# A change to a kernel

A Trainium2 kernel in raw Bass. Each change is traced through the code before it is run; then its result is given, and at the end why.

## The inputs

From the reference program:

~~~python
kernel_name = 'mk_macaron_d2_jaxref_r8_7617b0'
~~~

The reference program's inputs, by name, type and shape:

~~~text
L0_attn_x: float32 [4, 1024, 256]
L0_attn_wq: float32 [256, 256]
L0_attn_wk: float32 [256, 256]
L0_attn_wv: float32 [256, 256]
L0_attn_wo: float32 [256, 256]
L0_ffn_wq_gate: int32 [704, 256]
L0_ffn_s_gate: float32 [704]
L0_ffn_wq_up: int32 [704, 256]
L0_ffn_s_up: float32 [704]
L0_ffn_wq_down: int32 [256, 704]
L0_ffn_s_down: float32 [256]
L1_attn_W_qkv: float32 [256, 768]
L1_attn_W_o: float32 [256, 256]
L1_ffn_w_norm: float32 [256]
L1_ffn_w_router: float32 [256, 32]
L1_ffn_w_gate: float32 [32, 256, 176]
L1_ffn_w_up: float32 [32, 256, 176]
L1_ffn_w_down: float32 [32, 176, 256]
L1_ffn_sw_gate: float32 [256, 704]
L1_ffn_sw_up: float32 [256, 704]
L1_ffn_sw_down: float32 [704, 256]
L1_ffn_w_shared_gate: float32 [256, 1]
~~~

## The kernel

This version passes the check below. Parts that the changes do not touch are left out, as marked.

~~~python
import itertools
from contextlib import ExitStack
import concourse.bass as bass
from concourse import mybir
import numpy as np
F32 = mybir.dt.float32
BF16 = mybir.dt.bfloat16
F16 = mybir.dt.float16
I32 = mybir.dt.int32
U32 = mybir.dt.uint32
ALU = mybir.AluOpType
ACT = mybir.ActivationFunctionType
AX = mybir.AxisListType
P = 128
B, T, D = 4, 1024, 256
NTOK = B * T
NT = NTOK // P
TPB = T // P
KC = D // P
NH, HD = 16, 16
FF = 704
FB = -(-FF // P)
NE, TOPK, CAP, EF = 32, 4, 128, 176
EH = EF // 2
DEEP = 4
CT = 4
NCH = NT // CT
CW = CT * P
SUMS = 16
TRASH = P
# ... lines 31 to 37 left out
START = 1
CONST = {}
_at = 0
for _name, _w in (("ident", P), ("tri", P), ("mask_qk", P), ("mask_kq", P), ("expert", NE),
                  ("iota", P), ("token_hi", NT), ("token_lo", NT), ("spare", 1), ("rows", NH * T // 2), ("turns", 2 * T)):
# ... lines 43 to 48 left out
def constants():
# ... lines 50 to 59 left out
    token = p[:, None] + P * np.arange(NT)[None, :]
# ... lines 61 to 66 left out
    for _ in range(3):
        part = (rest.view(np.uint32) & np.uint32(0xFFFF0000)).view(np.float32)
        parts.append(part)
# ... lines 70 to 72 left out
    rows[6:9] = np.repeat(P * (np.arange(TPB) - TPB // 2), P)
    rows[9:12] = np.tile(p, TPB)
# ... lines 75 to 85 left out
class Core:
    def __init__(self, nc, ctx, dram):
        self.nc, self.dram, self.sems = nc, dram, []
        def sb(name, shape, dt=F32):
            return ctx.enter_context(nc.sbuf_tensor(name, shape, dt))
        self.x = sb("x", [P, NT, D])
        self.mv = sb("mv", [P, NT, 2])
        self.rstd = sb("rstd", [P, NT])
# ... lines 94 to 99 stand in the diff
        self.cdT = ctx.enter_context(self.nc.sbuf_tensor("cdT", [P, FB, D], F16))
        self.hscale = ctx.enter_context(self.nc.sbuf_tensor("hscale", [P, FB, 2], F32))
        self.oscale = ctx.enter_context(self.nc.sbuf_tensor("oscale", [P, D], F32))
        self.wqkvT = ctx.enter_context(self.nc.sbuf_tensor("wqkvT", [P, KC, 3 * D], F32))
        self.woT = ctx.enter_context(self.nc.sbuf_tensor("woT", [P, KC, D], F32))
    def second_weights(self, ctx):
        self.wgT = ctx.enter_context(self.nc.sbuf_tensor("wgT", [P, KC, FF], F32))
        self.wuT = ctx.enter_context(self.nc.sbuf_tensor("wuT", [P, KC, FF], F32))
        self.wdT = ctx.enter_context(self.nc.sbuf_tensor("wdT", [P, FB, D], F32))
    def clear_semaphores(self):
# ... lines 110 to 125 stand in the diff
        core.sems.append(semaphore)
        return semaphore
    return sb, ps, sem
def prepare_phase(core):
    nc, dram = core.nc, core.dram
    with ExitStack() as ctx:
        sb, ps, sem = scope(core, ctx)
# ... lines 133 to 141 left out
        bn = sb("p_bn", [P, NT, 6])
# ... lines 143 to 147 left out
        r_in, scaled, bned = sem("p_r_in"), sem("p_scaled"), sem("p_bned")
        tp = [ps(f"p_tp{i}", [P, 4, P]) for i in range(4)]
        c_in, q_in, s_in, w_in, x_in = sem("p_c_in"), sem("p_q_in"), sem("p_s_in", 0), sem("p_w_in"), [sem(f"p_x_in{b}") for b in range(B)]
        deq, turned, kept, stat = sem("p_deq"), sem("p_turned"), sem("p_kept"), sem("p_stat")
        jobs = []
        for q, (src, dst) in enumerate(((fg, core.cgT), (fu, core.cuT))):
            for kc in range(KC):
                for j in range(FB):
                    jobs.append((src[0:hid(j), j, kc * P:(kc + 1) * P], hid(j), P,
                                 dst[:, kc, j * P:j * P + hid(j)]))
        for j in range(FB):
            for kc in range(KC):
                jobs.append((fd[:, kc, j * P:j * P + hid(j)], P, hid(j), core.cdT[0:hid(j), j, kc * P:(kc + 1) * P]))
        nq = len(jobs)
        for w in range(4):
            dst = core.wqkvT if w < 3 else core.woT
            off = w * D if w < 3 else 0
            for kc in range(KC):
                for m in range(KC):
                    jobs.append((wn[:, w, m, kc * P:(kc + 1) * P], P, P,
# ... lines 168 to 170 left out
        with nc.Block() as block:
# ... lines 172 to 192 left out
            def _(act):
                for b in range(B):
                    act.dma_start(core.x[:, b * TPB:(b + 1) * TPB, :],
# ... lines 196 to 203 left out
            def _(dve):
                nc.vector.memset(core.eps[:, 0:1], LN_EPS)
                nc.vector.memset(core.eps[:, 1:2], RMS_EPS)
                dve.wait_ge(c_in, START + 16)
                nc.vector.tensor_copy(core.ident_b[:], core.const("ident"))
                for t in range(NT):
                    if t % TPB == 0:
                        dve.wait_ge(x_in[t // TPB], START + 16)
                    nc.vector.bn_stats(bn[:, t, :], core.x[:, t, :]).then_inc(bned, 1)
# ... lines 213 to 241 left out
                nc.vector.reciprocal(inv[:], top[:]).then_inc(scaled, 1)
# ... lines 243 to 246 left out
                for t in range(NT):
                    dve.wait_ge(bned, START + t + 1)
                    nc.vector.bn_aggr(core.mv[:, t, :], bn[:, t, :])
# ... lines 250 to 264 left out
def ffn0_phase(core, tag):
    nc = core.nc
    with ExitStack() as ctx:
        sb, ps, sem = scope(core, ctx)
# ... lines 269 to 273 left out
        silu2_s = sem(tag + "silu2")
# ... lines 275 to 278 left out
        hh_ready, hl_ready, out_s = sem(tag + "hh_s"), sem(tag + "hl_s"), sem(tag + "out_s")
        bn = sb(tag + "bn", [P, CT, 6])
# ... lines 281 to 284 left out
        meaned = sem(tag + "meaned")
        tp = ps(tag + "tp", [P, 2, KC, 2 * P])
        gate = ps(tag + "gate", [P, 2, CW])
        up = ps(tag + "up", [P, 2, CW])
        down = ps(tag + "down", [P, 2, 512])
        root, scales = sem(tag + "root"), sem(tag + "scales")
        normed, turned, xh_ready, xT_ready = (sem(tag + n) for n in ("normed", "turned", "xh_ready", "xT_ready"))
        gu_ready, silu_ready, h_ready = sem(tag + "gu"), sem(tag + "silu_s"), sem(tag + "h")
        down_ready, x_done, stats = sem(tag + "down_s"), sem(tag + "x_done"), sem(tag + "stats")
        ident = core.const("ident")
        nc.all_engine_barrier()
        with nc.Block() as block:
            def every(eng, chunk):
                chunk(0, 0, 2)
                with eng.Fori(0, (NCH - 4) // 2) as it:
                    for n in range(2):
                        chunk(it * 2 + n + 1, 1 - n, 2)
                for c in range(NCH - 3, NCH):
                    chunk(c, c % 2, NCH - 1 - c)
            @block.tensor
            def _(pe):
# ... lines 306 to 315 left out
                def gate_up(c, s, j):
# ... lines 317 to 321 left out
                    for w, acc in ((core.cgT, gate), (core.cuT, up)):
                        for k in range(KC):
                            for part in (xh, xl):
                                last = nc.tensor.matmul(acc[0:r, j % 2, :], w[:, k, j * P:j * P + r], part[:, s, k, :],
# ... lines 326 to 346 left out
                for i in range(CT):
                    down_proj(NCH - 1, 1, i)
            @block.gpsimd
            def _(pool):
                def add(c, i):
                    t = c * CT + i
                    pool.wait_ge(out_s, START + t + 1)
                    nc.gpsimd.tensor_tensor(at(core.x, t), out[:, i % 2, :], at(core.x, t), ALU.add).then_inc(x_done, 1)
# ... lines 355 to 362 left out
                for i in range(CT):
                    add(NCH - 1, i)
            @block.scalar
            def _(act):
                nc.scalar.activation(core.rstd[:], core.mv[:, :, 1], ACT.Sqrt, bias=core.eps[:, 0:1]).then_inc(root, 1)
# ... lines 368 to 382 left out
                def chunk(c, s, ahead):
                    for j in range(FB):
                        tanh(c, j)
                        if j:
                            upper_part(c, s, j - 1)
                        if j == 3 and ahead:
                            keep_xT(c + 1, 1 - s)
# ... lines 390 to 395 stand in the diff
                nc.vector.reciprocal(core.rstd[:], core.rstd[:]).then_inc(scales, 1)
                dve.wait_ge(scales, START + 1)
                nc.vector.tensor_scalar(core.rstd[:], core.rstd[:], LIFT, None, ALU.mult).then_inc(scales, 1)
                dve.wait_ge(scales, START + 2)
                def means(c):
# ... lines 401 to 407 left out
                def normalise(c, i):
# ... lines 409 to 413 left out
                    nc.vector.tensor_scalar(xn[:, i, :], at(core.x, t), mean[:, i:i + 1],
                                            col(core.rstd, t), ALU.subtract, ALU.mult).then_inc(normed, 1)
# ... lines 416 to 430 left out
                def residual(c, i):
                    t = c * CT + i
                    dve.wait_ge(down_ready, START + t + 1)
                    dve.wait_ge(x_done, START + c * CT + max(i - 1, 0))
                    nc.vector.tensor_tensor(out[:, i % 2, :], down[:, i % 2, 0:D], core.oscale[:], ALU.mult).then_inc(out_s, 1)
                def statistics(c, i):
                    dve.wait_ge(scales, START + 1)
                    dve.wait_ge(x_done, START + c * CT + i + 1)
                    nc.vector.bn_stats(bn[:, i, :], at(core.x, c * CT + i)).then_inc(stats, 1)
                def aggregate(c):
                    dve.wait_ge(stats, START + c * (CT + 1) + CT)
                    nc.vector.memset(carrier[:], 0.0)
                    for i in range(CT):
                        last = nc.vector.bn_aggr(mv4[:, i, :], bn[:, i, :])
                    last.then_inc(stats, 1)
                    dve.wait_ge(stats, START + (c + 1) * (CT + 1))
                    nc.vector.tensor_copy(core.mv[:, bass.ds(c * CT, CT), :], mv4[:])
# ... lines 448 to 472 left out
                every(dve, chunk)
                for i in range(CT):
                    residual(NCH - 1, i)
                for i in range(CT):
                    statistics(NCH - 1, i)
# ... lines 478 to 483 stand in the diff
    VALS = 2
    XW = D + NE
    XG = 2 * DEEP
    ROWS = 4
    STEPS = 17
    LAG = 3
    acc = dram["acc"]
    slots = [(c, j) for c in range(NCH) for j in range(FB)] + [(NCH, j) for j in range(CT + 1)]
    FIRST = NS * FB + 3
# ... lines 493 to 506 stand in the diff
        return max((m for m in range(n) if acc_bank(m) == acc_bank(n)), default=-1)
# ... lines 508 to 514 stand in the diff
        silu2 = sb(tag + "silu2", [P, 2, CW])
        hT = sb(tag + "hT", [P, 2, FB, CW])
        wn = sb(tag + "wn", [P, KC])
        wr = sb(tag + "wr", [P, KC, NR])
        both = sb(tag + "both", [P, NT])
        keep = sb(tag + "keep", [P, NT])
        shift = sb(tag + "shift", [P, NT])
        tmp = sb(tag + "tmp", [P, NT])
        zero = sb(tag + "zero", [P, XW])
# ... lines 524 to 529 left out
        hgate = sb(tag + "hgate", [P, NT])
# ... lines 531 to 537 left out
        before_ = sb(tag + "before", [P, RT + 1, NE], BF16)
        pos = sb(tag + "pos", [P, RT, TOPK])
        vals = sb(tag + "vals", [P, NT, VALS], BF16)
# ... lines 541 to 545 left out
        wgu = sb(tag + "wgu", [P, DEEP, KC, 2 * EF])
        wd = sb(tag + "wd", [EH, DEEP, 2, D])
        xg = sb(tag + "xg", [P, XG, XW])
        xgT = sb(tag + "xgT", [P, 2, KC, P])
        e_silu = sb(tag + "e_silu", [P, 2, EF])
        e_silu2 = sb(tag + "e_silu2", [P, 2, EF])
# ... lines 552 to 558 stand in the diff
        ranks = bank[:, 5, 0:RT * NE].rearrange("p (i e) -> p i e", i=RT)
        table = bank[:, 7, 0:VALS * NE].rearrange("p (v e) -> p v e", v=VALS)
        e_dn, e_ht, e_gu, e_tp = bank[:, 5, 0:D], bank[0:EH, 1, 0:D], bank[:, 6, 0:2 * EF], bank[:, 7, 0:D]
        names = ("w_in s_in zeroed root1 root2 scales setup cleared normed turned xT_kept logit_s lg_kept shifted exp_s gated route "
                 "masked ranked ranks_used pos_s chosen marked spotted tabled index_s gu silu_s silu2_s h_s down_s scaled x_done "
                 "e_turned xgT_s e_gu_s e_silu_s e_silu2_s e_h_s h_turned hT_s dn_s y_s posted finished stats aggregated sent")
        (w_in, s_in, zeroed, root1, root2, scales, setup, cleared, normed, turned, xT_kept, logit_s, lg_kept, shifted, exp_s, gated, route,
         masked, ranked, ranks_used, pos_s, chosen, marked, spotted, tabled, index_s, gu_ready, silu_ready, silu2_s, h_ready, down_ready, scaled,
         x_done, e_turned, xgT_s, e_gu_s, e_silu_s, e_silu2_s, e_h_s, h_turned, hT_s, dn_s, y_s, posted, finished, stats, aggregated,
         sent) = (sem(tag + n) for n in names.split())
        xn_sent = [sem(f"{tag}xn_sent{s}") for s in range(2)]
        back = [sem(f"{tag}back{s}") for s in range(ROWS)]
        w_slot = [sem(f"{tag}w_slot{s}") for s in range(DEEP)]
        gathered = [sem(f"{tag}gathered{s}", 0) for s in range(XG)]
        added = sem(tag + "added", 0)
        ident = core.const("ident")
        nc.all_engine_barrier()
        with nc.Block() as block:
            @block.sync
            def _(sp):
# ... lines 579 to 600 left out
                def rows_of(tensor, q):
                    return tensor[q * CW:(q + 1) * CW, :].rearrange("(i p) d -> p i d", p=P)
                def fetch(q):
                    if q >= ROWS:
                        sp.wait_ge(finished, START + q - ROWS + 1)
# ... lines 606 to 613 stand in the diff
                    send_xn(r)
                for e in range(DEEP, NE):
                    weights(e)
                sp.wait_ge(added, 16 * NE)
                for q in range(ROWS):
                    fetch(q)
                for q in range(NCH):
                    if final:
                        sp.wait_ge(finished, START + q + 1)
                        sp.dma_start(rows_of(dram["out"], q), core.x[:, q * CT:(q + 1) * CT, :]).then_inc(sent, 16)
                    if q + ROWS < NCH:
                        fetch(q + ROWS)
                if final:
                    sp.wait_ge(sent, START + 16 * NCH)
            @block.gpsimd
            def _(pool):
                def gather(e):
                    s = e % XG
                    if e >= XG:
                        pool.wait_ge(y_s, START + e - XG + 1)
# ... lines 634 to 637 left out
                def add(e):
                    pool.wait_ge(y_s, START + e + 1)
                    if e:
                        pool.wait_ge(added, 16 * e)
                    pool.sem_inc(posted, 1)
# ... lines 643 to 649 stand in the diff
                for e in range(DEEP):
                    gather(e)
                for n in range(NE + LAG):
                    if n + DEEP < NE:
                        gather(n + DEEP)
                    if n >= LAG:
                        add(n - LAG)
                pool.wait_ge(added, 16 * NE)
            @block.tensor
            def _(pe):
                def turn(r, p):
                    q = r * (RT // 2) + p
# ... lines 662 to 668 stand in the diff
                    last.then_inc(turned, 1)
                def route_logits(r):
                    pe.wait_ge(xT_kept, START + (r + 1) * RT // 2)
                    if r:
                        pe.wait_ge(ranks_used, START + r)
                    for i in range(RT):
                        for k in range(KC):
                            last = nc.tensor.matmul(logits[:, i, :], xT[:, k, (r * RT + i) * P:(r * RT + i + 1) * P], wr[:, k, :],
                                                    start=(k == 0), stop=(k == KC - 1))
                    last.then_inc(logit_s, 1)
# ... lines 679 to 684 left out
                def enter(r, i):
                    pe.wait_ge(spotted, START + r * 2 + i // (RT // 2) + 1)
                    pe.wait_ge(marked, START + r + 1)
                    for k in range(TOPK):
                        last = nc.tensor.matmul(bank[:, 7, 0:VALS * NE], spots[:, i, k, :], marks[:, i, k].rearrange("p v e -> p (v e)"),
                                                start=(r == 0 and i == 0 and k == 0), stop=(r == NS - 1 and i == RT - 1 and k == TOPK - 1))
                    last.then_inc(tabled, 1)
                def gate_up(c, j):
                    n, r = c * FB + j, hid(j)
                    if prior(n) >= 0:
                        pe.wait_ge(h_ready, START + prior(n) + 1)
# ... lines 696 to 702 stand in the diff
                                                    start=(k == 0), stop=(k == KC - 1))
                    last.then_inc(gu_ready, 1)
                def down_proj(c, i):
                    t = c * CT + i
# ... lines 707 to 713 stand in the diff
                                                core.wdT[0:r, j, :], start=(j == 0), stop=(j == FB - 1))
                    last.then_inc(down_ready, 1)
                def expert_gate_up(e):
                    s = e % DEEP
                    pe.wait_ge(xgT_s, START + e + 1)
# ... lines 719 to 740 left out
                def expert_down(e):
                    pe.wait_ge(hT_s, START + e + 1)
                    if e:
                        pe.wait_ge(y_s, START + e)
# ... lines 745 to 753 left out
                    if n < NE:
                        expert_turn(n)
                    if 0 <= n - 3 < NE:
                        expert_down(n - 3)
                pe.wait_ge(s_in, START + 48)
# ... lines 759 to 771 stand in the diff
                    if j in (2, 3) and 0 < c < NS:
                        for i in range(RT // 2):
                            enter(c - 1, (j - 2) * (RT // 2) + i)
                    if j == 1 and c == NS:
                        for i in range(RT):
# ... lines 777 to 779 left out
                    if c < NS - 1 and j >= 2:
# ... lines 781 to 784 left out
            def _(act):
                nc.scalar.activation(core.rstd[:], core.mv[:, :, 1], ACT.Sqrt, bias=core.eps[:, 0:1]).then_inc(root1, 1)
                act.wait_ge(scales, START + 3)
                nc.scalar.activation(both[:], tmp[:], ACT.Sqrt, bias=core.eps[:, 1:2]).then_inc(root2, 1)
                act.wait_ge(s_in, START + 48)
# ... lines 790 to 796 stand in the diff
                def route_exps(r):
                    act.wait_ge(lg_kept, START + r + 1)
                    nc.scalar.activation(hgate[:, r * RT:(r + 1) * RT], lg[:, :, NE], ACT.Exp, scale=-1.0).then_inc(exp_s, 1)
                    act.wait_ge(shifted, START + r + 1)
                    nc.scalar.activation(prob[:], prob[:], ACT.Exp).then_inc(exp_s, 1)
                def tanh(c, j):
# ... lines 803 to 806 left out
                    nc.scalar.activation(silu[0:r, j % 2, :], bank[0:r, acc_bank(n), :], ACT.Tanh, scale=0.5).then_inc(silu_ready, 1)
                def scale_x(c, i):
                    t = c * CT + i
                    nc.scalar.activation(core.x[:, t, :], core.x[:, t, :], ACT.Identity, scale=keep[:, t:t + 1],
                                         bias=shift[:, t:t + 1]).then_inc(scaled, 1)
# ... lines 812 to 834 left out
                for c, j in slots:
                    if c < NCH:
                        tanh(c, j)
                    if j == 1 and c < NS:
                        route_exps(c)
                    if c == 0 and j == 0:
                        act.wait_ge(scales, START + 8)
                    if c < NCH and j >= 2:
                        act.wait_ge(normed, START + (c + 1) * CT)
                        scale_x(c, j - 2)
                    if c < NS - 1 and j >= 2:
# ... lines 846 to 851 stand in the diff
                def scale_step(instruction):
                    nonlocal steps
                    steps += 1
                    instruction.then_inc(scales, 1)
                    dve.wait_ge(scales, START + steps)
                dve.wait_ge(root1, START + 1)
                scale_step(nc.vector.reciprocal(core.rstd[:], core.rstd[:]))
                scale_step(nc.vector.tensor_tensor(tmp[:], core.rstd[:], core.mv[:, :, 1], ALU.mult))
                scale_step(nc.vector.tensor_tensor(tmp[:], tmp[:], core.rstd[:], ALU.mult))
# ... lines 861 to 864 left out
                scale_step(nc.vector.reciprocal(both[:], both[:]))
                scale_step(nc.vector.tensor_tensor(both[:], both[:], core.rstd[:], ALU.mult))
                def normalise(r, i):
# ... lines 868 to 871 left out
                    nc.vector.tensor_scalar(xn[:, r % 2, i, 0:D], core.x[:, t, :], core.mv[:, t, 0:1], both[:, t:t + 1],
                                            ALU.subtract, ALU.mult).then_inc(normed, 1)
                def hidden(c, j):
# ... lines 875 to 878 left out
                    nc.vector.scalar_tensor_tensor(out=silu2[0:r, j % 2, :], in0=silu[0:r, j % 2, :], scalar=1.0,
                                                   in1=bank[0:r, acc_bank(n), :], op0=ALU.add, op1=ALU.mult).then_inc(silu2_s, 1)
                    dve.wait_ge(silu2_s, START + n + 1)
                    nc.vector.tensor_tensor(hT[0:r, c % 2, j, :], silu2[0:r, j % 2, :], bank[0:r, 2 + acc_bank(n), :], ALU.mult).then_inc(h_ready, 1)
                def residual(c, i):
# ... lines 884 to 886 left out
                    nc.vector.scalar_tensor_tensor(out=core.x[:, t, :], in0=bank[:, down_bank(c, i), 0:D], scalar=hgate[:, t:t + 1],
                                                   in1=core.x[:, t, :], op0=ALU.mult, op1=ALU.add).then_inc(x_done, 1)
# ... lines 889 to 894 left out
                def shift_logits(r):
# ... lines 896 to 901 left out
                    nc.vector.tensor_tensor(prob[:], lg[:, :, 0:NE], spread(lmax[:], 2, NE), ALU.subtract).then_inc(shifted, 1)
                def choose(r):
# ... lines 904 to 907 left out
                    link(r, nc.vector.reciprocal(total[:], total[:]))
                    link(r, nc.vector.tensor_tensor(prob[:], prob[:], spread(total[:], 2, NE), ALU.mult))
# ... lines 910 to 913 left out
                    nc.vector.reciprocal(mine, mine)
# ... lines 915 to 918 left out
                def count_experts(r):
                    link(r, nc.vector.tensor_copy(topf[:], topi[:, :, 0:TOPK]))
                    expert = spread(spread(core.const("expert"), 1, TOPK), 1, RT)
                    link(r, nc.vector.tensor_tensor(hot[:], expert, spread(topf[:], 3, NE), ALU.is_equal))
# ... lines 923 to 930 left out
                def locate(r):
                    dve.wait_ge(ranked, START + r + 1)
                    nc.vector.tensor_tensor(hotr[:], hot[:], spread(ranks, 2, TOPK), ALU.mult).then_inc(ranks_used, 1)
                    if r:
                        dve.wait_ge(tabled, START + r * RT)
                    own = spread(vals[:, r * RT:(r + 1) * RT, :], 3, NE)
                    for k in range(TOPK):
                        last = nc.vector.tensor_tensor(marks[:, :, k], spread(hot[:, :, k, :], 2, VALS), own, ALU.mult)
# ... lines 939 to 941 left out
                def spot(r, half):
# ... lines 943 to 945 left out
                    for i in range(half * (RT // 2), (half + 1) * (RT // 2)):
                        last = nc.vector.tensor_tensor(spots[:, i], spread(core.const("iota"), 1, TOPK), spread(pos[:, i, :], 2, CAP),
                                                       ALU.is_equal)
                    last.then_inc(spotted, 1)
                def list_experts():
                    dve.wait_ge(tabled, START + NS * RT)
# ... lines 952 to 958 left out
                def expert_step(n):
# ... lines 960 to 968 left out
                    e = n - LAG
                    if 0 <= e < NE:
                        dve.wait_ge(dn_s, START + e + 1)
                        if e > 1:
                            dve.wait_ge(added, 16 * (e - 1))
                        nc.vector.tensor_scalar(ys[:, e % 2, :], e_dn, xg[:, e % XG, D + e:D + e + 1], 0.25, ALU.mult, ALU.mult).then_inc(y_s, 1)
                def finish(q):
                    tiles = core.x[:, q * CT:(q + 1) * CT, :]
# ... lines 977 to 983 stand in the diff
                        last.then_inc(stats, 1)
                for i in range(RT):
                    normalise(0, i)
                nc.vector.memset(zero[:], 0.0).then_inc(cleared, 1)
                scale_step(nc.vector.tensor_scalar(keep[:], core.rstd[:], 0.5, 1.0, ALU.mult, ALU.add))
                scale_step(nc.vector.tensor_tensor(shift[:], core.rstd[:], core.mv[:, :, 0], ALU.mult))
# ... lines 990 to 993 left out
                for c, j in slots:
                    if c < NCH:
# ... lines 996 to 998 left out
                    if c < NS:
# ... lines 1000 to 1009 left out
                    if c < NS - 1 and 1 <= j <= 4:
                        for i in range(2):
                            normalise(c + 1, 2 * (j - 1) + i)
                    if 0 < c < NS and j in (0, 1):
                        spot(c - 1, j)
                    if c == NS - 1 and j == 5:
                        spot(c, 0)
                    if c == NS and j == 0:
                        spot(c - 1, 1)
                    if c == NS and j == 2:
                        list_experts()
                    for n in per_slot.get((c, j), ()):
                        expert_step(n)
# ... lines 1023 to 1030 stand in the diff
    shape = list(u.shape)
    shape[axis] = n
# ... lines 1033 to 1038 stand in the diff
    NG = NH // GH
    BG = B * NG
    HALF = 512
    QH = T // HALF
    KPH = HALF // P
    VS = HD + 1
    SB = 3
    NJ = 8
    units = [(h, kt, max(0, kt - KPH * h) * P if second else 0)
             for h in range(QH) for kt in range(KPH * (h + 1) if second else TPB)]
    U = len(units)
    chunks = [(j, qt, kh, min(HALF, (qt + 1) * P - kh * HALF) if second else HALF)
              for j in range(GH) for qt in range(TPB) for kh in range(2)
              if not second or (qt + 1) * P > kh * HALF]
# ... lines 1053 to 1070 left out
    for G in range(BG):
        b, g = G // NG, G % NG
        if g == 0:
# ... lines 1074 to 1077 left out
            if b + 1 < B:
                for k in range(4):
                    beside[G, 2 * k].append(("tokens", b + 1, k))
                    beside[unit_of("value", b + 1, k)].append(("value", b + 1, k))
                for n in range(NJ):
                    beside[unit_of("proj", b + 1, n)].append(("proj", b + 1, n))
# ... lines 1084 to 1088 left out
    order = opening + [x for G in range(BG) for u in range(U) for x in beside[G, u]] + closing
    place = {x: n for n, x in enumerate(order)}
    by_act = ("tokens", "proj", "value", "turn_o")
    n_act = list(itertools.accumulate(x[0] in by_act for x in order))
    def freed_at(x):
# ... lines 1094 to 1100 stand in the diff
        Z = sb(tag + "Z", [P, 2, HALF])
        R = sb(tag + "R", [P, HALF])
        parts = sb(tag + "parts", [P, 4, 3, HALF], BF16)
        QT = sb(tag + "QT", [WM, NH, T], BF16)
        KT = sb(tag + "KT", [WM, NH, T], BF16)
        V = sb(tag + "V", [P, TPB, NH, HD])
        Vg = sb(tag + "Vg", [P, NG, TPB, GH * VS + VW - VS])
        E = sb(tag + "E", [P, 2, GH, HALF])
        Ysb = sb(tag + "Ysb", [P, 2, HALF])
        rden = sb(tag + "rden", [P, 2, KPH, GH])
        mx = sb(tag + "mx", [P, GH, TPB, 2])
        m = sb(tag + "m", [P, GH, TPB])
        mrest = sb(tag + "mrest", [P, GH, TPB])
        mparts = sb(tag + "mparts", [P, GH, 3, TPB], BF16)
# ... lines 1115 to 1122 stand in the diff
            core.wqkvT = sb(tag + "wqkvT", [P, KC, 3 * D])
            core.woT = sb(tag + "woT", [P, KC, D])
        bank = ps(tag + "bank", [P, 8, HALF])
        ident, ident_b = core.const("ident"), core.ident_b
        names = ("w_in t_in root scales ones masked normed filled freed_dve freed_act shuffled roped roped_dve "
                 "high rest mid split_s parted parted_dve rows_in v_group m_step mT_kept m_rows scored exps pv y_kept y_step stats aggregated")
# ... lines 1129 to 1134 stand in the diff
            return (E[:, 0, n, :], E[:, 1, n, :]) if b == 0 and n < 4 else (Z[:, n % 2, :], R[:])
        def slot(x):
            return bank[:, 5 + place[x] % SB, :]
        nc.all_engine_barrier()
        with nc.Block() as block:
            @block.sync
            def _(sp):
# ... lines 1142 to 1144 left out
                if second:
# ... lines 1146 to 1171 left out
                def rows(G):
                    sp.wait_ge(mT_kept, START + G + 1)
                    for j in range(GH):
                        dst = QT[W:WM, G % NG * GH + j, :].rearrange("r (q c) -> r q c", c=P)
                        sp.dma_start(dst, mT[j * 3 * TPB:(j + 1) * 3 * TPB, :]).then_inc(m_rows, 16)
# ... lines 1177 to 1186 left out
                for b in range(1, B):
                    for n in range(NJ):
                        G, u = unit_of("proj", b, n)
                        todo.append((G * U + u + 4, write, (b, n)))
                    for g in range(NG):
                        G, u = unit_of("proj", b, 3 if g < 2 else 7)
                        todo.append((max(G * U + u + 5, ((b - 1) * NG + g + 1) * U), load, (b, g)))
                for _, step, which in sorted(todo, key=lambda x: x[0]):
                    step(*which)
            @block.gpsimd
            def _(pool):
                def split(b, n):
# ... lines 1199 to 1202 left out
                    if second:
# ... lines 1204 to 1232 left out
                if not second:
# ... lines 1234 to 1249 left out
            def _(pe):
                def fill(x):
# ... lines 1252 to 1255 left out
                    if kind == "chunk":
                        G, (j, qt, kh, w) = x[1] // C, chunks[x[1] % C]
                        b, h = G // NG, G % NG * GH + j
                        if x[1] == 0 and second:
# ... lines 1260 to 1263 left out
                        diag = second and qt * P < kh * HALF + w <= (qt + 1) * P
# ... lines 1265 to 1268 left out
                    elif kind == "turn_m":
                        pe.wait_ge(m_step, START + (x[1] + 1) * 5)
                        last = nc.tensor.transpose(out[0:GH * 3 * TPB].bitcast(BF16)[:, 0:P],
# ... lines 1272 to 1276 left out
                    elif kind == "tokens":
                        pe.wait_ge(normed, START + x[1] * TPB + 2 * x[2] + 2)
# ... lines 1279 to 1309 left out
                def score_pair(G, u, pair):
# ... lines 1311 to 1313 left out
                    for j in (2 * pair, 2 * pair + 1):
                        h = G % NG * GH + j
                        out = bank[:, j, c0:HALF]
                        diag = second and kt >= KPH * half
# ... lines 1318 to 1322 left out
                def pv_unit(G, u):
                    half, kt, c0 = units[u]
                    first, final = u == 0 or units[u - 1][0] != half, u == U - 1 or units[u + 1][0] != half
# ... lines 1326 to 1330 left out
                    for j in range(GH):
                        last = nc.tensor.matmul(bank[VW * j:VW * (j + 1), 4, c0:HALF], Vg[:, G % NG, kt, VS * j:VS * j + VW],
                                                E[:, u % 2, j, c0:HALF], start=first, stop=final, tile_position=(0, VW * j))
                    last.then_inc(pv, 1)
                if second:
# ... lines 1336 to 1338 left out
                if not second:
# ... lines 1340 to 1352 left out
                            pv_unit(G - 1, U - 1)
                        for x in beside[G, u][2:]:
                            fill(x)
                pv_unit(BG - 1, U - 1)
                for x in closing:
# ... lines 1358 to 1364 stand in the diff
                        return
                    act.wait_ge(filled, START + place[x] + 1)
                    if kind == "tokens":
                        dst = xT[:, :, 2 * x[2] * P:2 * (x[2] + 1) * P]
                        last = nc.scalar.activation(dst, out.rearrange("p (k c) -> p k c", k=KC), ACT.Copy)
# ... lines 1370 to 1383 left out
                def exp_pair(G, u, pair):
# ... lines 1385 to 1388 left out
                    nc.scalar.activation(E[:, u % 2, 2 * pair:2 * pair + 2, c0:HALF], bank[:, 2 * pair:2 * pair + 2, c0:HALF],
                                         ACT.Exp).then_inc(exps, 1)
                def keep_y(G, half):
# ... lines 1392 to 1395 left out
                    nc.scalar.activation(Ysb[:, half, :], bank[:, 4, :], ACT.Copy).then_inc(y_kept, 1)
                def cast(n):
                    if second:
# ... lines 1399 to 1405 left out
                for x in opening:
                    take(x)
                    if x == ("proj", 0, 3):
                        cast(0)
                        for n in range(4):
# ... lines 1411 to 1416 stand in the diff
                        for x in beside[G, u][0:1]:
                            take(x)
                        exp_pair(G, u, 1)
                        if u == 0 and G:
                            keep_y(G - 1, 1)
                        if u and units[u][0] != units[u - 1][0]:
                            keep_y(G, 0)
                        for x in beside[G, u][1:]:
                            take(x)
# ... lines 1426 to 1435 stand in the diff
                    if i >= 4:
                        dve.wait_ge(filled, START + place["tokens", b, (i - 4) // 2] + 1)
                    nc.vector.tensor_scalar(xn[:, i % 4, :], core.x[:, t, :], core.mv[:, t, 0:1], core.rstd[:, t:t + 1],
                                            ALU.subtract, ALU.mult).then_inc(normed, 1)
                def shuffle(b, n):
                    if second:
# ... lines 1442 to 1449 left out
                def turned(n):
                    z, r = staged(0, n)
                    if second:
# ... lines 1453 to 1479 left out
                def take(x):
# ... lines 1481 to 1487 left out
                    elif kind == "turn_m":
                        dve.wait_ge(m_rows, START + x[1] * GH * 16)
                        nc.vector.tensor_copy(mT[:], out[0:GH * 3 * TPB].bitcast(BF16)[:, 0:P]).then_inc(mT_kept, 1)
                        dve.wait_ge(mT_kept, START + x[1] + 1)
                        dve.sem_inc(freed_dve, 1)
                    elif kind == "turn_y":
# ... lines 1494 to 1498 left out
                        nc.vector.reciprocal(rden[:, half], z[:, :, :, HD]).then_inc(y_step, 1)
                        dve.wait_ge(y_step, START + G * 2 + half + 1)
                        dst = y[:, half * KPH:(half + 1) * KPH, g * GH * HD:(g + 1) * GH * HD].rearrange("p i (j d) -> p i j d", d=HD)
                        nc.vector.tensor_tensor(dst, z[:, :, :, 0:HD], spread(rden[:, half], 3, HD), ALU.mult).then_inc(freed_dve, 1)
                    else:
                        b, n = x[1], x[2]
                        tiles = core.x[:, b * TPB + 2 * n:b * TPB + 2 * n + 2, :]
# ... lines 1506 to 1511 left out
                def statistics(b, n):
                    dve.wait_ge(freed_dve, freed_at(("out", b, n)))
                    for i in range(2):
                        nc.vector.bn_stats(bn8[:, 2 * n + i, :], core.x[:, b * TPB + 2 * n + i, :]).then_inc(stats, 1)
                def aggregate(b):
                    dve.wait_ge(stats, START + (b + 1) * TPB)
                    for i in range(TPB):
                        last = nc.vector.bn_aggr(core.mv[:, b * TPB + i, :], bn8[:, i, :])
                    last.then_inc(aggregated, 1)
                    dve.wait_ge(aggregated, START + b + 1)
                for i in range(TPB):
                    normalise(0, i)
                if second:
# ... lines 1525 to 1531 left out
                    turned(n)
                    if n:
                        middle(n - 1)
                    if n > 1:
                        lower(n - 2)
# ... lines 1537 to 1542 stand in the diff
                        shuffle(0, x[1] // 7)
                    if x == ("chunk", C - 1):
# ... lines 1545 to 1550 stand in the diff
                        if g == 0 and u < 4 and b + 1 < B:
                            normalise(b + 1, 2 * u)
                            normalise(b + 1, 2 * u + 1)
                        for x in beside[G, u]:
                            take(x)
                        for x in beside[G, u - 1] if u else beside[G - 1, U - 1] if G else ():
# ... lines 1557 to 1565 left out
def program(nc, dram):
    nc.disable_value_cache = True
    with ExitStack() as ctx:
        ctx.enter_context(nc.allow_non_contiguous_dma(reason="per-channel scales, once"))
        core = Core(nc, ctx, dram)
        dram["xn"] = nc.dram_tensor("normalised", (NTOK + TRASH, D + NE), F32, kind="Internal").ap()
        dram["acc"] = nc.dram_tensor("acc", (NTOK + TRASH, D), F32, kind="Internal").ap()
        dram["parts"] = nc.dram_tensor("parts", (B, 2, 3, D, T), BF16, kind="Internal").ap()
# ... lines 1574 to 1589 left out
def kernel(**inputs):
# ... lines 1591 to 1597 left out
    for name, a in arrays.items():
        dram[name[3:]] = nc.dram_tensor(name, a.shape, mybir.dt.from_np(a.dtype), kind="ExternalInput").ap()
    dram["out"] = nc.dram_tensor("out_0", OUT_SHAPE, F32, kind="ExternalOutput").ap()
# ... lines 1601 to 1603 left out
~~~

## The check

Each version is built for the chip and then run in the instruction-level simulator with its race detector on. The run must end, and the outputs must be finite and agree with the reference within bounds. A version can fail by a data race, a semaphore race, a deadlock, NaN or inf, wrong values, a read of memory that it has not written, or a refusal by the build. The simulator fills memory that was never written with NaN and refuses most reads of bytes that still belong to an earlier tile.

## Change 1, to the kernel above

~~~diff
--- before.py
+++ after.py
@@ -94,6 +94,7 @@
         self.consts = sb("consts", [P, NKEPT])
         self.ident_b = sb("ident_b", [P, P], BF16)
         self.eps = sb("eps", [P, 2])
+        self.rooted = sb("rooted", [P, 1])
     def first_weights(self, ctx):
         self.cgT = ctx.enter_context(self.nc.sbuf_tensor("cgT", [P, KC, FF], F16))
         self.cuT = ctx.enter_context(self.nc.sbuf_tensor("cuT", [P, KC, FF], F16))
@@ -110,16 +111,18 @@
         self.nc.clear_and_free_semaphores(self.sems)
         self.nc.all_engine_barrier()
         self.sems = []
+    def want_root(self):
+        self.nc.scalar.activation(self.rooted[:], self.eps[:, 0:1], ACT.Sqrt)
     def const(self, name):
         lo, hi = CONST[name]
         return self.consts[:, lo:hi]
-def scope(core, ctx):
+def scope(core, ctx, start=START):
     nc = core.nc
     def sb(name, shape, dt=F32):
         return ctx.enter_context(nc.sbuf_tensor(name, shape, dt))
     def ps(name, shape, dt=F32):
         return ctx.enter_context(nc.psum_tensor(name, shape, dt))
-    def sem(name, start=START):
+    def sem(name, start=start):
         semaphore = nc.alloc_semaphore(name=name)
         if start:
             nc.sync.sem_inc(semaphore, start)
@@ -390,6 +393,7 @@
                     upper_part(c, s, FB - 1)
                 keep_xT(0, 0)
                 every(act, chunk)
+                core.want_root()
             @block.vector
             def _(dve):
                 dve.wait_ge(root, START + 1)
@@ -478,6 +482,7 @@
                 aggregate(NCH - 1)
 def mixture_phase(core, tag, load, final):
     nc, dram = core.nc, core.dram
+    START = 0
     NR = NE + 1
     RT = 8
     NS = NT // RT
@@ -493,14 +498,12 @@
     per_slot = {}
     step, n = 0, FIRST
     while step < NE + LAG:
-        k = min(2 + n % 2, NE + LAG - step)
+        k = min(2, NE + LAG - step)
         per_slot[slots[n]] = range(step, step + k)
         step, n = step + k, n + 1
     LAST = n - 1
-    finishes = {}
-    for q in range(NCH):
-        finishes.setdefault(max(n + 3 + q // 2, (q + 1) * FB + CT), []).append(q)
-    finishes = {slots[n]: qs for n, qs in finishes.items()}
+    finishes = {slots[n]: qs for n, qs in ((len(slots) - 6, (0,)), (len(slots) - 5, (1,)), (len(slots) - 4, (2,)),
+                                           (len(slots) - 3, (3,)), (len(slots) - 2, (4,)), (len(slots) - 1, (5, 6, 7)))}
     def acc_bank(n):
         return 0 if FIRST <= n <= LAST else n % 2
     def prior(n):
@@ -508,7 +511,7 @@
     def down_bank(c, i):
         return 4 + i % 2 if c == NCH - 1 else 4
     with ExitStack() as ctx:
-        sb, ps, sem = scope(core, ctx)
+        sb, ps, sem = scope(core, ctx, START)
         xn = sb(tag + "xn", [P, 2, RT, XW])
         xT = sb(tag + "xT", [P, KC, NTOK])
         silu = sb(tag + "silu", [P, 2, CW])
@@ -552,7 +555,7 @@
         e_h = sb(tag + "e_h", [P, 2, EF])
         e_hT = sb(tag + "e_hT", [EH, 2, 2, P])
         ys = sb(tag + "ys", [P, 2, D])
-        bn = sb(tag + "bn", [P, NT, 6])
+        bn = sb(tag + "bn", [P, TPB, 6])
         back_in = xn[:].rearrange("p s i d -> p (s i d)")[:, 0:ROWS * CT * D].rearrange("p (q i d) -> p q i d", q=ROWS, i=CT)
         bank = ps(tag + "bank", [P, 8, 512])
         logits = bank[:, 5, 0:RT * NR].rearrange("p (i e) -> p i e", i=RT)
@@ -606,8 +609,7 @@
                     sp.dma_start(back_in[:, q % ROWS], rows_of(acc, q)).then_inc(back[q % ROWS], 16)
                 sp.wait_ge(cleared, START + 1)
                 sp.dma_start(dram["xn"][NTOK:NTOK + TRASH, :], zero[:]).then_inc(zeroed, 16)
-                for q in range(NT + 1):
-                    sp.dma_start(acc[q * P:(q + 1) * P, :], zero[:, 0:D]).then_inc(zeroed, 16)
+                sp.dma_start(acc.rearrange("(q p) d -> p q d", p=P), spread(zero[:, 0:D], 1, NT + 1)).then_inc(zeroed, 16)
                 for e in range(DEEP):
                     weights(e)
                 for r in range(NS):
@@ -643,7 +645,7 @@
                     nc.gpsimd.indirect_dma_start(out=acc, out_offset=bass.IndirectOffsetOnAxis(ap=index[:, e:e + 1], axis=0),
                                                  in_=ys[:, e % 2, :], in_offset=None, compute_op=ALU.add,
                                                  bounds_check=NTOK + TRASH - 1, oob_is_err=True).then_inc(added, 16)
-                pool.wait_ge(zeroed, START + 16 * (NT + 2))
+                pool.wait_ge(zeroed, START + 16 * 2)
                 for s in range(2):
                     pool.wait_ge(xn_sent[s], START + 16 * (NS // 2))
                 pool.wait_ge(index_s, START + 3)
@@ -662,7 +664,7 @@
                     pe.wait_ge(normed, START + r * RT + 2 * p + 2)
                     if r:
                         pe.wait_ge(xT_kept, START + q)
-                    out = (bank[:, 6, :] if r else bank[:, p, :]).rearrange("p (k c) -> p k c", k=KC)
+                    out = (bank[:, 6, :] if r else bank[:, 4 + p, :]).rearrange("p (k c) -> p k c", k=KC)
                     for i in range(2):
                         for k in range(KC):
                             last = nc.tensor.transpose(out[:, k, i * P:(i + 1) * P], xn[:, r % 2, 2 * p + i, k * P:(k + 1) * P], ident)
@@ -696,7 +698,7 @@
                     if n > LAST and acc_bank(n):
                         pe.wait_ge(hT_s, START + NE)
                     if j == 0:
-                        pe.wait_ge(xT_kept, START + max((c + 1) * CT // 2, RT // 2))
+                        pe.wait_ge(xT_kept, START + (c + 1) * CT // 2)
                     for w, out in ((core.wgT, bank[:, acc_bank(n), :]), (core.wuT, bank[:, 2 + acc_bank(n), :])):
                         for k in range(KC):
                             last = nc.tensor.matmul(out[0:r, :], w[:, k, j * P:j * P + r], xT[:, k, c * CW:(c + 1) * CW],
@@ -707,7 +709,9 @@
                     if i == 0:
                         pe.wait_ge(h_ready, START + (c + 1) * FB)
                     if t:
-                        pe.wait_ge(x_done, START + t - (1 if down_bank(c, i) != down_bank(c, i - 1) and i else 0))
+                        pe.wait_ge(x_done, START + t - (1 if i and down_bank(c, i) != down_bank(c, i - 1) else 0))
+                    if down_bank(c, i) == 5:
+                        pe.wait_ge(y_s, START + NE)
                     for j in range(FB):
                         r = hid(j)
                         last = nc.tensor.matmul(bank[:, down_bank(c, i), 0:D], hT[0:r, c % 2, j, i * P:(i + 1) * P],
@@ -759,13 +763,12 @@
                 pe.wait_ge(setup, START + 1)
                 for p in range(RT // 2):
                     turn(0, p)
-                route_logits(0)
                 if load:
                     pe.wait_ge(w_in, START + 64)
                 for c, j in slots:
                     if c < NCH:
                         gate_up(c, j)
-                    if j == 0 and 0 < c < NS:
+                    if j == 0 and c < NS:
                         route_logits(c)
                     if j == 4 and c < NS:
                         rank(c)
@@ -790,7 +793,7 @@
                 def keep_xT(r, p):
                     q = r * (RT // 2) + p
                     act.wait_ge(turned, START + q + 1)
-                    out = (bank[:, 6, :] if r else bank[:, p, :]).rearrange("p (k c) -> p k c", k=KC)
+                    out = (bank[:, 6, :] if r else bank[:, 4 + p, :]).rearrange("p (k c) -> p k c", k=KC)
                     for k in range(KC):
                         last = nc.scalar.activation(xT[:, k, 2 * q * P:2 * (q + 1) * P], out[:, k, :], ACT.Copy, scale=wn[:, k:k + 1])
                     last.then_inc(xT_kept, 1)
@@ -846,6 +849,8 @@
                         keep_xT(c + 1, j - 2)
                     for n in per_slot.get((c, j), ()):
                         expert_step(n)
+                if not final:
+                    core.want_root()
             @block.vector
             def _(dve):
                 steps = 0
@@ -977,7 +982,7 @@
                     dve.wait_ge(back[q % ROWS], START + 16 * (q // ROWS + 1))
                     dve.wait_ge(x_done, START + (q + 1) * CT)
                     nc.vector.tensor_tensor(tiles, tiles, back_in[:, q % ROWS], ALU.add).then_inc(finished, 1)
-                    if not final:
+                    if q < TPB // CT and not final:
                         dve.wait_ge(finished, START + q + 1)
                         for i in range(CT):
                             last = nc.vector.bn_stats(bn[:, q * CT + i, :], core.x[:, q * CT + i, :])
@@ -1023,8 +1028,8 @@
                     for q in finishes.get((c, j), ()):
                         finish(q)
                 if not final:
-                    dve.wait_ge(stats, START + NCH)
-                    for t in range(NT):
+                    dve.wait_ge(stats, START + TPB // CT)
+                    for t in range(TPB):
                         nc.vector.bn_aggr(core.mv[:, t, :], bn[:, t, :])
 def spread(ap, axis, n):
     u = ap.unsqueeze(axis)
@@ -1033,6 +1038,7 @@
     return u.to_broadcast(shape)
 def attention_phase(core, tag, second):
     nc, dram = core.nc, core.dram
+    START = 0
     W = 6 * HD + (6 if second else 0)
     WM = W + 3
     GH = 4
@@ -1094,7 +1100,7 @@
         n = place[x]
         return START + (n_act[n] if x[0] in by_act else n + 1 - n_act[n])
     with ExitStack() as ctx:
-        sb, ps, sem = scope(core, ctx)
+        sb, ps, sem = scope(core, ctx, START)
         xn = sb(tag + "xn", [P, 4, D])
         y = sb(tag + "y", [P, TPB, D])
         xT = sb(tag + "xT", [P, KC, T])
@@ -1115,8 +1121,10 @@
         mT = sb(tag + "mT", [GH * 3 * TPB, P], BF16)
         yT = sb(tag + "yT", [P, 2, KC, 2 * P])
         bn8 = sb(tag + "bn8", [P, TPB, 6])
+        known = TPB if second else NT
         if second:
             masks = sb(tag + "masks", [P, 2, P], BF16)
+            bnr = sb(tag + "bnr", [P, NT - TPB, 6])
         else:
             turns = sb(tag + "turns", [P, 2, T])
         if second:
@@ -1129,6 +1137,8 @@
         (w_in, t_in, root, scales, ones, masked, normed, filled, freed_dve, freed_act, shuffled, roped, roped_dve,
          high, rest, mid, split_s, parted, parted_dve, rows_in, v_group, m_step, mT_kept, m_rows, scored, exps, pv, y_kept, y_step, stats,
          aggregated) = (sem(tag + n) for n in names.split())
+        if second:
+            stats_rest, known_rest, root_rest = (sem(tag + n) for n in ("stats_rest", "known_rest", "root_rest"))
         written = [sem(f"{tag}written{s}") for s in range(4)]
         loaded = [sem(f"{tag}loaded{g}") for g in range(NG)]
         def staged(b, n):
@@ -1358,7 +1368,7 @@
                     fill(x)
             @block.scalar
             def _(act):
-                nc.scalar.activation(core.rstd[:], core.mv[:, :, 1], ACT.Sqrt, bias=core.eps[:, 0:1]).then_inc(root, 1)
+                nc.scalar.activation(core.rstd[:, 0:known], core.mv[:, 0:known, 1], ACT.Sqrt, bias=core.eps[:, 0:1]).then_inc(root, 1)
                 def take(x):
                     kind, out = x[0], slot(x)
                     if kind not in by_act:
@@ -1411,6 +1421,9 @@
                             if n < 3:
                                 cast(n + 1)
                             cast_rest(n)
+                        if second:
+                            act.wait_ge(known_rest, START + 1)
+                            nc.scalar.activation(core.rstd[:, TPB:NT], core.mv[:, TPB:NT, 1], ACT.Sqrt, bias=core.eps[:, 0:1]).then_inc(root_rest, 1)
                 for G in range(BG):
                     for u in range(U):
                         exp_pair(G, u, 0)
@@ -1426,10 +1439,11 @@
                 keep_y(BG - 1, 1)
                 for x in closing:
                     take(x)
+                core.want_root()
             @block.vector
             def _(dve):
                 dve.wait_ge(root, START + 1)
-                nc.vector.reciprocal(core.rstd[:], core.rstd[:]).then_inc(scales, 1)
+                nc.vector.reciprocal(core.rstd[:, 0:known], core.rstd[:, 0:known]).then_inc(scales, 1)
                 dve.wait_ge(scales, START + 1)
                 def normalise(b, i):
                     t = b * TPB + i
@@ -1537,6 +1551,14 @@
                 middle(3)
                 lower(2)
                 lower(3)
+                if second:
+                    for t in range(TPB, NT):
+                        last = nc.vector.bn_stats(bnr[:, t - TPB, :], core.x[:, t, :])
+                    last.then_inc(stats_rest, 1)
+                    dve.wait_ge(stats_rest, START + 1)
+                    for t in range(TPB, NT):
+                        last = nc.vector.bn_aggr(core.mv[:, t, :], bnr[:, t - TPB, :])
+                    last.then_inc(known_rest, 1)
                 for x in opening:
                     take(x)
                     if x in (("chunk", 28), ("chunk", 35), ("chunk", 42), ("chunk", 49)):
@@ -1545,6 +1567,10 @@
                         maxima(0)
                 for G in range(BG):
                     b, g = G // NG, G % NG
+                    if second and G == 0:
+                        dve.wait_ge(root_rest, START + 1)
+                        nc.vector.reciprocal(core.rstd[:, TPB:NT], core.rstd[:, TPB:NT]).then_inc(scales, 1)
+                        dve.wait_ge(scales, START + 2)
                     for u in range(U):
                         if u == m_unit and G + 1 < BG:
                             maxima(G + 1)
~~~

### Trace

1. Hunks in order.
- Core gains `rooted` [P,1]. `want_root` runs an ACT Sqrt from `eps` into it. `scope` and `sem` take a start value.
- ffn0: `want_root` after `every(act, chunk)`.
- Mixture: local `START = 0`; expert steps 2 per slot; `finishes` as a fixed table; `bn` has TPB tiles.
- Mixture: one zeroing DMA for `acc`, `zeroed` target 32; first turns in banks 4..7; `xT_kept` wait lowered; `y_s` wait before bank 5; `route_logits(0)` moved; `want_root` if not final; statistics only for q < 2.
- Attention: `START = 0`, `known`, `bnr`, three semaphores, a later Sqrt and reciprocal for tiles 8..31, `want_root`.

2. Start values. Could a semaphore start at one value while its waits assume another? Both phases call `scope(core, ctx, START)` with local 0, so `if start:` skips the `sem_inc`. The nested functions, `freed_at` among them, close over the same local 0. `gathered` and `added` already began at 0, and their waits (`16 * e`, `16 * NE`) carry no START. ffn0 keeps the module's 1 on both sides. In the mixture, the printed waits without an event before them are guarded, as by `if r`, `if e`, `if t`. For `down_proj(7, 1)` the target is 28, not 0. The counts agree.

3. `want_root`. Who writes `eps`? `nc.vector.memset(core.eps[:, 0:1], LN_EPS)` in prepare, and each later phase opens with `nc.all_engine_barrier()`. The only reader or writer of `rooted` is ACT, one write per phase with a barrier between. SBUF in and out is legal for ScalarE. The value is the root of a positive constant, hence finite, and it reaches no output. Closed.

4. First turns. `turn(0, p)` writes banks 4, 5, 6, 7 for p = 0..3, and `keep_xT(0, p)` reads the same ones. `gate_up(0, 0)` now waits `xT_kept` >= 2. It writes banks 0 and 2 and reads xT columns 0..511, which pairs 0 and 1 fill. ACT may still read banks 6 and 7; the banks differ.
`gate_up(0, 1)` writes 1 and 3, also free. Chunk c needs pairs up to 2c+1, and the wait is 2c+2: 4 for c=1, 16 for c=7. Closed.

5. Does `route_logits(0)` meet a turn in bank 5? It waits `xT_kept` >= 4, so all four banks have been read. Only afterwards come `turn(1, ..)` in bank 6, `down_proj` in bank 4 and the table in bank 7. Could moving it behind `gate_up(0, 0)` block? That call has `prior(0) = -1` and needs only `xT_kept`; the next one, `gate_up(0, 1)`, comes after the logits. With `load` it also sits behind `w_in`, fed by SP DMAs whose lines are left out, though nothing printed makes SP need logits before weights. PE reaches the logits without help from a consumer of them.

6. Expert schedule. FB = 6, NS = 4, so FIRST = 27; `slots` has 48 + 5 = 53 entries. 35 steps at 2 per slot take 18 slots, 27..44, the last with one step. LAST = 44, slot (7,2). PE, ACT and DVE all use `per_slot`.
Bank 0/2 serves n = 27..44: prior(27) = 26, so `h_ready` >= 27 also frees bank 1 of n = 25 before `e_ht` uses it. prior(28) = 27, prior(44) = 43. For n = 45, bank 1, PE waits `hT_s` >= 32, and all expert steps are already issued at slot 44. prior(46) = 44. Closed.

7. Bank 5 at the end. `down_proj(7, 1)` writes bank 5 after `y_s` >= 32, so the last `e_dn` was read; DVE makes that increment at step 34, slot 44. The `x_done` targets are 28, 28, 29, 30 for i = 0..3. For i=2, 29 means tile 28 left bank 4; for i=3, 30 means tile 29 left bank 5. The rewritten condition has the same value as the old one. Closed.

8. Finishes. Chunks 0,1,2,3,4 fall in slots 47..51, and 5,6,7 in slot 52. Are the residuals issued before? The passing formula's lower limit `(q + 1) * FB + CT` gives 10, 16, 22, 28, 34, 40, 46, 52: each new slot is at or past it. Does `back` arrive? SP fetches 0..3 after `added` reaches 512, whose `y_s` increments end at slot 44. `fetch(4)` needs `finished` >= 1, `fetch(7)` needs 4, all before slot 52. No cycle. `back_in` uses 4096 of the 4608 columns of `xn`, and experts and routing are over.

9. Zeroing. `acc` has 4224 rows = 33 × 128, viewed [128, 33, 256]; `spread(zero[:, 0:D], 1, NT + 1)` is [128, 33, 256]. The repeated dimension is only in the source; the Trainium skill's DMA page permits a repeating source and forbids the repeat in the destination. Each HBM row is named once. Two DMAs share `zeroed`, but Pool waits the full 32, so partial engine counts cannot satisfy it. `cleared` orders the memset first. Closed.

10. Statistics. q = 0 and 1 write `bn` indices 0..7 of 8; `stats` reaches 2 = TPB // CT. `mv` is refreshed only for tiles 0..7. Who supplies 8..31? In second attention DVE runs `bn_stats` into `bnr` 0..23, waits `stats_rest`, then `bn_aggr` into `mv` 8..31 and `known_rest`. The phase list is left out; first attention takes `known = NT`, and ffn0 stores `mv` for every chunk.

11. Second attention's chain. ACT waits `known_rest` after `("proj", 0, 3)` and after all `cast`/`cast_rest` for n = 0..3. DVE needs those for `middle`, `lower` of the same n, then produces `known_rest` before taking opening items. Some bodies are left out. ACT's Sqrt writes `rstd` 8..31; DVE waits `root_rest`, reciprocates, waits `scales` >= 2, and only then `normalise(1, ..)` reads columns 8 on. Tiles 0..7 use the first `root`. `aggregate(0)` writes `mv` 0..7 later; `aggregate(1)` comes after batch 1 is normalised. x is not updated before `bn_stats`, since "out" items come later on the same DVE queue, behind the wait for `stats_rest`. Closed.

12. Space in second attention, bytes, assuming the second weights are held and VW = 32. Core: 32768+256+128+256+8+4 = 33420, consts up to `spare` 737×4 = 2948, weights 17408: 53776. xn, y, xT 20480; Z, R, parts 18432; QT, KT 65536; V 8192; Vg 10624; E 16384; Ysb 4096: 197520. Small m/mx/rden/mparts tensors 832, mT 256, yT 4096, bn8 192, masks 512: 203408. wqkvT and woT 8192, bnr 576: 212176. The usable space is about 212,800, so about 600 remain; 32-byte padding costs about 80. It fits, narrowly, with NKEPT and VW unprinted. Mixture shrinks by 576.

13. Weighing. No certain fault emerges. The riskiest new access is the late `rstd[:, TPB:NT]` pair, closed by `dve.wait_ge(root_rest, START + 1)` and `dve.wait_ge(scales, START + 2)`. Remaining doubts are the tight space total and the unprinted bodies. The forecast is that the version passes.

Verdict before the run: it passes the check (chance of passing: 83 in 100).

### Result

The version passed the check. It also gave the right result on a Trainium2 chip.

## Why change 1 passed

A near version failed with a data race:

~~~text
PsumBankConflict: PSUM bank conflict (core 0): PE WRITE(d4_bank) and the earlier Activation READ(d4_bank) both use PSUM bank 2, partitions 0-31, and nothing orders them: the earlier instruction is Activation instruction #898 and engine PE is only synchronized with Activation instructions through #896.
Prior Instruction I-20280 : ACT Activation out=[dt.float32@d4_xT_set+4608:[[8192, 128], [1, 256]]] in=[dt.float32@d4_bank_set+1280:[[4096, 128], [1, 256]], 0, dt.float32@d4_wn_set+1:[[2, 128], [1, 1]], 0] func=ActivationFunctionType.Copy  update:S[d4_xT_kept]++1
[cut]
~~~

From that version to this one:

~~~diff
--- before.py
+++ after.py
@@ -665,5 +665,5 @@
                     if r:
                         pe.wait_ge(xT_kept, START + q)
-                    out = (bank[:, 6, :] if r else bank[:, p, :]).rearrange("p (k c) -> p k c", k=KC)
+                    out = (bank[:, 6, :] if r else bank[:, 4 + p, :]).rearrange("p (k c) -> p k c", k=KC)
                     for i in range(2):
                         for k in range(KC):
@@ -794,5 +794,5 @@
                     q = r * (RT // 2) + p
                     act.wait_ge(turned, START + q + 1)
-                    out = (bank[:, 6, :] if r else bank[:, p, :]).rearrange("p (k c) -> p k c", k=KC)
+                    out = (bank[:, 6, :] if r else bank[:, 4 + p, :]).rearrange("p (k c) -> p k c", k=KC)
                     for k in range(KC):
                         last = nc.scalar.activation(xT[:, k, 2 * q * P:2 * (q + 1) * P], out[:, k, :], ACT.Copy, scale=wn[:, k:k + 1])
~~~

The place most likely to break is the first chunk's start. `gate_up(0, 0)` now waits only `START + (c + 1) * CT // 2`, that is `xT_kept` >= 2, so ACT may still be in `keep_xT(0, 2)` or `keep_xT(0, 3)`. The matmuls write banks 0 and 2 (`acc_bank(n)`, `2 + acc_bank(n)`).

With `bank[:, p, :]`, pair 2 sits in bank 2. The near version's message shows this. The ACT read at `d4_bank_set+1280` is bank 2, column 256 (k = 1), and its output at `d4_xT_set+4608` is 4096 + 512, so k = 1 and q = 2. PE is synchronised through #896 and the reader is #898. Likely #896 is the last copy of pair 1, which is what a wait for 2 covers. The PE write is cut; likely it is the `core.wuT` matmul of `gate_up(0, 0)`.

With `bank[:, 4 + p, :]` on both PE and ACT, the late reads are in banks 6 and 7. `gate_up(0, 1)` writes 1 and 3, also clear of them. `route_logits(0)` in bank 5 waits `xT_kept` >= 4. The earlier passing kernel kept banks 0..3 safe with `max((c + 1) * CT // 2, RT // 2)`, which is 4.

The deciding rule is in the message and in the Trainium skill's PSUM page: two engines must not use one bank and quadrant at once.

The trace in hindsight. The forecast was right. Step 4 decided it: it names banks 6 and 7, which hold pairs 2 and 3, as possibly still being read after a wait of 2 and separates them from the banks written; step 5 closes bank 5.

Step 12, "Mixture shrinks by 576": `bn` loses 24 × 24 = 576 bytes, but `rooted` adds 4, so the net is 572. The other sums recount correctly.

Step 13 ranks the late `rstd` pair as riskiest, while the near run shows the first turns' banks were the sharper place.

Steps 5 and 11 lean on left-out bodies, and step 12 on unprinted NKEPT and VW, an assumed set of held weights and a padding guess. The pass settles the space doubt and the ordering in this build. The chip run gave the right result.

To carry over. When a wait on a PSUM evacuation is lowered so that matmuls start earlier, list the banks of the evacuations the new count no longer covers and check that none is a bank those matmuls write.
